# A change to a kernel

A Trainium2 kernel in Tile for eight cores. Each change is traced through the code before it is run; then its result is given, and at the end why.

## The inputs

From the reference program:

~~~python
kernel_name = 'mk_macaron_d1_jaxref_r8_043eac'
_drawn_inputs = setup_float32
def setup_float32(seed: int=0):
    np.random.seed(seed)
    _w = jnp.asarray
    def _L0_attn_setup():
        import jax, jax.numpy as jnp
        import numpy as np
        from jax import lax
        N_EMBD = 128
        N_HEAD = 16
        HEAD_DIM = N_EMBD // N_HEAD
        EPS = 1e-06
        B, T = (4, 256)
        def _feature_map(x):
            return jax.nn.elu(x) + 1.0
        key = jax.random.key(0)
        ks = jax.random.split(key, 5)
        scale = 1.0 / np.sqrt(N_EMBD)
        return {'x': jax.random.normal(ks[0], (B, T, N_EMBD), jnp.float32), 'W_attn': jax.random.normal(ks[1], (N_EMBD, 3 * N_EMBD), jnp.float32) * scale, 'b_attn': jax.random.normal(ks[2], (3 * N_EMBD,), jnp.float32) * 0.01, 'W_proj': jax.random.normal(ks[3], (N_EMBD, N_EMBD), jnp.float32) * scale, 'b_proj': jax.random.normal(ks[4], (N_EMBD,), jnp.float32) * 0.01}
    _L0_attn_in = _L0_attn_setup()
    def _L0_ffn_setup():
        import jax, jax.numpy as jnp
        import numpy as np
        B, S = (4, 64)
        H = 128
        I = 352
        E = 8
        K = 2
        IS = 176
        key = jax.random.key(0)
        ks = jax.random.split(key, 8)
        def init(k, shape, fan_in):
            return (jax.random.normal(k, shape, jnp.float32) / np.sqrt(fan_in)).astype(jnp.float32)
        return {'hidden_states': jax.random.normal(ks[0], (B, S, H), jnp.float32), 'gate_w': init(ks[1], (H, E), H), 'Wg': init(ks[2], (E, H, I), H), 'Wu': init(ks[3], (E, H, I), H), 'Wd': init(ks[4], (E, I, H), I), 'Sg': init(ks[5], (H, IS), H), 'Su': init(ks[6], (H, IS), H), 'Sd': init(ks[7], (IS, H), IS)}
    _L0_ffn_in = _L0_ffn_setup()
    _d = {'L0_attn_x': _L0_attn_in['x'], 'L0_attn_W_attn': _L0_attn_in['W_attn'], 'L0_attn_b_attn': _L0_attn_in['b_attn'], 'L0_attn_W_proj': _L0_attn_in['W_proj'], 'L0_attn_b_proj': _L0_attn_in['b_proj'], 'L0_ffn_gate_w': _L0_ffn_in['gate_w'], 'L0_ffn_Wg': _L0_ffn_in['Wg'], 'L0_ffn_Wu': _L0_ffn_in['Wu'], 'L0_ffn_Wd': _L0_ffn_in['Wd'], 'L0_ffn_Sg': _L0_ffn_in['Sg'], 'L0_ffn_Su': _L0_ffn_in['Su'], 'L0_ffn_Sd': _L0_ffn_in['Sd']}
    _x0 = _d['L0_attn_x']
    _d['L0_attn_x'] = jax.random.normal(jax.random.fold_in(jax.random.key(0), 1), (32, 256, 128), dtype=_x0.dtype)
    del _x0
    return _d
def setup_float32(seed=0):
    import zlib
    import numpy as np
    out = dict(_drawn_inputs(seed))
    spreads = {}
    factors = {'L0_attn_b_attn': 3.526, 'L0_attn_b_proj': 3.795}
    for name, (base, spread) in spreads.items():
        noise = np.random.default_rng([zlib.crc32(name.encode()), seed]).standard_normal(out[name].shape)
        drawn = base * np.exp(spread * noise) if base else spread * noise
        out[name] = jnp.asarray(drawn.astype(out[name].dtype))
    for name, factor in factors.items():
        out[name] = (out[name] * factor).astype(out[name].dtype)
    return out
def setup_inputs():
    return {k: jnp.asarray(v).astype(jnp.bfloat16) for k, v in setup_float32(0).items()}
~~~

## The kernel

This version passes the check below.

~~~python
from concourse import bass, mybir
F32 = mybir.dt.float32
BF = mybir.dt.bfloat16
ALU = mybir.AluOpType
ACT = mybir.ActivationFunctionType
AX = mybir.AxisListType
def input_shard_spec():
    return {"L0_attn_x": (("core_a", "core_b", "hbm"), None, None)}
def kernel(tc, ins, outs):
    nc = tc.nc
    out = outs[0]
    x_d = ins["L0_attn_x"]
    E, H, I = ins["L0_ffn_Wg"].shape
    IS = ins["L0_ffn_Sg"].shape[1]
    NTOK = x_d.shape[0] * x_d.shape[1]
    NT = NTOK // 128
    NB = NT // 2
    EI = E * I
    TOT = EI + IS
    NI = (TOT + 127) // 128
    NR = EI // 128
    PAD = NI * 128
    NS = NI // 2
    NH, HD = 16, 8
    from contextlib import ExitStack
    with ExitStack() as es:
        cst = es.enter_context(tc.tile_pool(name="cst", bufs=1))
        wk = es.enter_context(tc.tile_pool(name="wk", bufs=2))
        xp = es.enter_context(tc.tile_pool(name="xp", bufs=3))
        hp = es.enter_context(tc.tile_pool(name="hp", bufs=6))
        sgp = es.enter_context(tc.tile_pool(name="sgp", bufs=14))
        pg = es.enter_context(tc.tile_pool(name="pg", bufs=2, space=bass.MemoryType.PSUM))
        pu = es.enter_context(tc.tile_pool(name="pu", bufs=2, space=bass.MemoryType.PSUM))
        po = es.enter_context(tc.tile_pool(name="po", bufs=1, space=bass.MemoryType.PSUM))
        pm = es.enter_context(tc.tile_pool(name="pm", bufs=3, space=bass.MemoryType.PSUM))
        dr = es.enter_context(tc.tile_pool(name="dr", bufs=3, space=bass.MemoryType.DRAM))
        xb = cst.tile([128, NT, 128], BF, name="xb")
        xf = x_d[:, :, :].flatten_outer_dims().rearrange("(t p) h -> p t h", p=128)
        Wg = cst.tile([128, PAD], BF, name="Wg")
        Wu = cst.tile([128, PAD], BF, name="Wu")
        Wd = cst.tile([128, NI, 128], BF, name="Wd")
        gw = cst.tile([128, E], BF, name="gw")
        Wa = cst.tile([128, 3 * H], BF, name="Wa")
        Wp = cst.tile([128, H], BF, name="Wp")
        ba = cst.tile([128, 3 * H], BF, name="ba")
        bp = cst.tile([128, H], BF, name="bp")
        nc.sync.dma_start(out=xb[:, 0:2, :], in_=xf[:, 0:2, :])
        nc.scalar.dma_start(out=gw[:], in_=ins["L0_ffn_gate_w"][:, :])
        nc.sync.dma_start(out=xb[:, 2:NT, :], in_=xf[:, 2:NT, :])
        nc.scalar.dma_start(out=Wg[:, 0:EI].rearrange("h (e i) -> h e i", e=E),
                            in_=ins["L0_ffn_Wg"][:, :, :].rearrange("e h i -> h e i"))
        nc.sync.dma_start(out=Wu[:, 0:EI].rearrange("h (e i) -> h e i", e=E),
                          in_=ins["L0_ffn_Wu"][:, :, :].rearrange("e h i -> h e i"))
        nc.sync.dma_start(out=Wg[:, EI:TOT], in_=ins["L0_ffn_Sg"][:, :])
        nc.sync.dma_start(out=Wu[:, EI:TOT], in_=ins["L0_ffn_Su"][:, :])
        ident = cst.tile([128, 128], BF, name="ident")
        nc.gpsimd.memset(ident[:], 1.0)
        nc.gpsimd.affine_select(out=ident[:], in_=ident[:], pattern=[[-1, 128]], compare_op=ALU.is_equal,
                                fill=0.0, base=0, channel_multiplier=1)
        mhalf = cst.tile([128, 8], F32, name="mhalf")
        nc.gpsimd.memset(mhalf[:], -0.5)
        jmat = cst.tile([128, 128], BF, name="jmat")
        nc.vector.memset(jmat[:], 1.0 / 128)
        warm = cst.tile([128, 1], F32, name="warm")
        nc.scalar.activation(out=warm[:], in_=mhalf[:, 0:1], func=ACT.Silu)
        NCP = 3
        ccp = [cst.tile([128, 2, 128], BF, name=f"ccp{k}") for k in range(NCP)]
        for k in range(NCP):
            nc.vector.memset(ccp[k][:], 0.0)
        pgw = pm.tile([128, E], F32, name="pgw", tag="m")
        nc.tensor.matmul(pgw[:], jmat[:], gw[:], start=True, stop=True)
        gc = cst.tile([128, E], F32, name="gc")
        nc.vector.tensor_sub(out=gc[:], in0=gw[:], in1=pgw[:])
        gch = cst.tile([128, E], BF, name="gch")
        nc.vector.tensor_copy(out=gch[:], in_=gc[:])
        gcl = cst.tile([128, E], BF, name="gcl")
        nc.vector.tensor_sub(out=gcl[:], in0=gc[:], in1=gch[:])
        cross = {}
        for t in range(NR):
            e0, e1 = (128 * t) // I, (128 * t + 127) // I
            if e0 != e1:
                cross[t] = (e0, e1, e1 * I - 128 * t)
        cidx = {t: k for k, t in enumerate(cross)}
        Wx = cst.tile([128, max(1, len(cross)), 2, 128], BF, name="Wx")
        bd = cst.tile([128, NH], F32, name="bd")
        jm = cst.tile([128, 4], F32, name="jm")
        tri = cst.tile([128, 128], BF, name="tri")
        ones = cst.tile([128, 256], BF, name="ones")
        mone = cst.tile([128, 1], F32, name="mone")
        def late_setup():
            nc.vector.memset(Wx[:], 0.0)
            nc.vector.memset(Wg[:, TOT:PAD], 0.0)
            nc.vector.memset(Wu[:, TOT:PAD], 0.0)
            nc.vector.memset(Wd[:, NI - 1, :], 0.0)
            nc.vector.memset(ba[:], 0.0)
            nc.vector.memset(ba[32:33, 0:2 * H], 1.0)
            nc.vector.memset(bp[:], 0.0)
            nc.vector.memset(ones[:], 1.0)
            nc.vector.memset(mone[:], -1.0)
            nc.scalar.dma_start(out=Wd[:, 0:NR, :],
                                in_=ins["L0_ffn_Wd"][:, :, :].flatten_outer_dims().rearrange("(t p) h -> p t h", p=128))
            nc.sync.dma_start(out=Wd[:, NR, :], in_=ins["L0_ffn_Sd"][0:128, :])
            nc.sync.dma_start(out=Wd[0:IS - 128, NR + 1, :], in_=ins["L0_ffn_Sd"][128:IS, :])
            yield
            for k, (t, (e0, e1, sp)) in enumerate(cross.items()):
                nc.gpsimd.tensor_copy(out=Wx[:, k, 0, 0:sp], in_=Wu[:, 128 * t:128 * t + sp])
                nc.gpsimd.tensor_copy(out=Wx[:, k, 1, sp:128], in_=Wu[:, 128 * t + sp:128 * t + 128])
            yield
            nc.sync.dma_start(out=Wa[:], in_=ins["L0_attn_W_attn"][:, :])
            nc.sync.dma_start(out=Wp[:], in_=ins["L0_attn_W_proj"][:, :])
            nc.sync.dma_start(out=ba[0:1, :], in_=ins["L0_attn_b_attn"][:].rearrange("(o f) -> o f", o=1))
            nc.sync.dma_start(out=bp[0:1, :], in_=ins["L0_attn_b_proj"][:].rearrange("(o f) -> o f", o=1))
            nc.gpsimd.memset(tri[:], 1.0)
            nc.gpsimd.affine_select(out=tri[:], in_=tri[:], pattern=[[1, 128]], compare_op=ALU.is_ge,
                                    fill=0.0, base=0, channel_multiplier=-1)
            yield
            nc.gpsimd.memset(bd[:], 1.0)
            nc.gpsimd.affine_select(out=bd[:], in_=bd[:], pattern=[[-HD, NH]], compare_op=ALU.is_ge,
                                    fill=0.0, base=0, channel_multiplier=1)
            nc.gpsimd.affine_select(out=bd[:], in_=bd[:], pattern=[[HD, NH]], compare_op=ALU.is_ge,
                                    fill=0.0, base=HD - 1, channel_multiplier=-1)
            nc.vector.tensor_reduce(out=jm[:], in_=bd[:].rearrange("p (g j) -> p j g", j=4), op=ALU.add, axis=AX.X)
        X0 = [xb[:, 2 * b:2 * b + 2, :] for b in range(NB)]
        X1 = [cst.tile([128, 2, 128], F32, name=f"x1_{b}") for b in range(NB)]
        X2 = [cst.tile([128, 2, 128], F32, name=f"x2_{b}") for b in range(NB)]
        def stats(src):
            st = wk.tile([128, 2, 6], F32, name="st")
            mv = wk.tile([128, 2, 2], F32, name="mv")
            for i in range(2):
                nc.vector.bn_stats(out=st[:, i, :], in_=src[:, i, :])
            for i in range(2):
                nc.vector.bn_aggr(out=mv[:, i, :], in_=st[:, i, :])
            rs = wk.tile([128, 2], F32, name="rs")
            ve = wk.tile([128, 2], F32, name="ve")
            nc.vector.tensor_scalar_add(out=ve[:], in0=mv[:, :, 1], scalar1=1e-5)
            nc.gpsimd.tensor_tensor(out=rs[:], in0=ve[:], in1=mhalf[:, 0:2], op=ALU.pow)
            return mv, rs
        def apply_ln(eng, dst, src, mv, rs):
            for i in range(2):
                eng.tensor_scalar(out=dst[:, i, :], in0=src[:, i, :], scalar1=mv[:, i, 0:1],
                                  scalar2=rs[:, i:i + 1], op0=ALU.subtract, op1=ALU.mult)
        st_all = {}
        def stats_x(b0, b1):
            n = 2 * (b1 - b0)
            st = cst.tile([128, n, 6], F32, name=f"stx{b0}")
            mv = cst.tile([128, n, 2], F32, name=f"mvx{b0}")
            ve = cst.tile([128, n], F32, name=f"vex{b0}")
            rs = cst.tile([128, n], F32, name=f"rsx{b0}")
            for i in range(n):
                nc.vector.bn_stats(out=st[:, i, :], in_=xb[:, 2 * b0 + i, :])
            for i in range(n):
                nc.vector.bn_aggr(out=mv[:, i, :], in_=st[:, i, :])
            nc.vector.tensor_scalar_add(out=ve[:], in0=mv[:, :, 1], scalar1=1e-5)
            nc.gpsimd.tensor_tensor(out=rs[:], in0=ve[:], in1=mhalf[:, 0:n], op=ALU.pow)
            for b in range(b0, b1):
                k = 2 * (b - b0)
                st_all[b] = (mv[:, k:k + 2, :], rs[:, k:k + 2])
        npre = [0]
        def prep(src, raw, res, first=False, xst=None):
            mv, rs = stats(src) if xst is None else st_all[xst]
            yield
            hi = wk.tile([128, 2, 128], BF, name="hi")
            xT = xp.tile([128, 2, 256], BF, name="xT")
            if raw:
                pt = pm.tile([128, 2, 256], BF, name="pt", tag="m")
                for i in range(2):
                    nc.tensor.transpose(pt[:, 1, 128 * i:128 * i + 128], src[:, i, :], ident[:])
                apply_ln(nc.vector, hi, src, mv, rs)
                yield
                for i in range(2):
                    nc.tensor.transpose(pt[:, 0, 128 * i:128 * i + 128], hi[:, i, :], ident[:])
                nc.scalar.copy(out=xT[:], in_=pt[:])
                res["xT"] = xT
                yield
                pl = pm.tile([128, 2, E], F32, name="pl", tag="m")
                for i in range(2):
                    xs = xT[:, 1, 128 * i:128 * i + 128]
                    nc.tensor.matmul(pl[:, i, :], xs, gch[:], start=True, stop=False)
                    nc.tensor.matmul(pl[:, i, :], xs, gcl[:], start=False, stop=True)
            else:
                xn = wk.tile([128, 2, 128], F32, name="xn")
                apply_ln(nc.vector, xn, src, mv, rs)
                yield
                nc.gpsimd.tensor_copy(out=hi[:], in_=xn[:])
                lo = wk.tile([128, 2, 128], BF, name="lo")
                nc.gpsimd.tensor_sub(out=lo[:], in0=xn[:], in1=hi[:])
                yield
                pt = pm.tile([128, 2, 256], BF, name="pt", tag="m")
                for i in range(2):
                    nc.tensor.transpose(pt[:, 0, 128 * i:128 * i + 128], hi[:, i, :], ident[:])
                for i in range(2):
                    nc.tensor.transpose(pt[:, 1, 128 * i:128 * i + 128], lo[:, i, :], ident[:])
                nc.scalar.copy(out=xT[:], in_=pt[:])
                res["xT"] = xT
                yield
                pl = pm.tile([128, 2, E], F32, name="pl", tag="m")
                for i in range(2):
                    nc.tensor.matmul(pl[:, i, :], xT[:, 0, 128 * i:128 * i + 128], gw[:], start=True, stop=False)
                    nc.tensor.matmul(pl[:, i, :], xT[:, 1, 128 * i:128 * i + 128], gw[:], start=False, stop=True)
            mx = wk.tile([128, 2, 8], F32, name="mx")
            for i in range(2):
                nc.vector.max(out=mx[:, i, :], in_=pl[:, i, :])
            sm = wk.tile([128, 2, 1], F32, name="sm")
            nc.vector.tensor_add(out=sm[:], in0=mx[:, :, 0:1], in1=mx[:, :, 1:2])
            z = wk.tile([128, 2, E], F32, name="z")
            nc.vector.scalar_tensor_tensor(out=z[:], in0=sm[:].to_broadcast([128, 2, E]), scalar=-0.5, in1=pl[:],
                                           op0=ALU.mult, op1=ALU.add)
            mk = wk.tile([128, 2, E], F32, name="mk")
            nc.vector.tensor_tensor(out=mk[:], in0=pl[:], in1=mx[:, :, 1:2].to_broadcast([128, 2, E]), op=ALU.is_ge)
            th = wk.tile([128, 2, E], F32, name="th")
            if raw:
                for i in range(2):
                    nc.scalar.activation(out=th[:, i, :], in_=z[:, i, :], func=ACT.Tanh, scale=rs[:, i:i + 1])
            else:
                nc.scalar.activation(out=th[:], in_=z[:], func=ACT.Tanh)
            yield
            cc = ccp[npre[0] % NCP]
            npre[0] += 1
            nc.vector.scalar_tensor_tensor(out=cc[:, :, 0:E], in0=th[:], scalar=1.0, in1=mk[:], op0=ALU.add,
                                           op1=ALU.mult)
            yield
            pc = pm.tile([128, 256], BF, name="pc", tag="m")
            for i in range(2):
                nc.tensor.transpose(pc[:, 128 * i:128 * i + 128], cc[:, i, :], ident[:])
            cT = wk.tile([E, 256], BF, name="cT")
            nc.scalar.mul(out=cT[:], in_=pc[0:E, :], mul=0.5)
            cd = dr.tile([E, 256], BF, name="cd")
            nc.sync.dma_start(out=cd[:], in_=cT[:])
            cb = wk.tile([128, E, 256], BF, name="cb")
            nc.sync.dma_start(out=cb[:], in_=cd[:].partition_broadcast(128))
            yield
            xc = xp.tile([128, E, 256], BF, name="xc")
            res["xc"] = xc
            for e in range(E):
                eng = nc.gpsimd
                if first and e in (0, 1, 3, 5, 6):
                    eng = nc.vector
                eng.tensor_tensor(out=xc[:, e, :], in0=cb[:, e, :], in1=xT[:, 0, :], op=ALU.mult)
                if e % 2 == 1:
                    yield
        def attn(src, dst):
            mv, rs = stats(src)
            yield
            hi = wk.tile([128, 2, 128], BF, name="hia")
            apply_ln(nc.vector, hi, src, mv, rs)
            v1 = wk.tile([128, 2, NH, HD + 1], BF, name="v1")
            nc.gpsimd.memset(v1[:, :, :, HD:HD + 1], 1.0)
            yield
            pt = pm.tile([128, 256], BF, name="pta", tag="m")
            for i in range(2):
                nc.tensor.transpose(pt[:, 128 * i:128 * i + 128], hi[:, i, :], ident[:])
            xT = wk.tile([128, 256], BF, name="xTa")
            nc.scalar.copy(out=xT[:], in_=pt[:])
            yield
            pqk = pm.tile([128, 2, 256], F32, name="pqk", tag="m")
            for c in range(2):
                nc.tensor.matmul(pqk[:, c, :], Wa[:, 128 * c:128 * c + 128], xT[:], start=True, stop=False)
                nc.tensor.matmul(pqk[:, c, :], ba[:, 128 * c:128 * c + 128], ones[:], start=False, stop=True)
            ex = wk.tile([128, 2, 256], F32, name="ex")
            nc.scalar.activation(out=ex[:], in_=pqk[:], func=ACT.Exp, bias=mone[:])
            yield
            pv = pm.tile([128, 2, 128], F32, name="pv", tag="m")
            for i in range(2):
                nc.tensor.matmul(pv[:, i, :], xT[:, 128 * i:128 * i + 128], Wa[:, 256:384], start=True, stop=False)
                nc.tensor.matmul(pv[:, i, :], ones[:, 0:128], ba[:, 256:384], start=False, stop=True)
            phi = wk.tile([128, 2, 256], BF, name="phi")
            nc.vector.scalar_tensor_tensor(out=phi[:], in0=ex[:], scalar=1.0, in1=pqk[:], op0=ALU.min, op1=ALU.max)
            nc.scalar.copy(out=v1[:, :, :, 0:HD], in_=pv[:].rearrange("p i (h d) -> p i h d", h=NH))
            yield
            qm = wk.tile([128, 4, 256], BF, name="qm")
            for j in range(4):
                nc.vector.tensor_scalar_mul(out=qm[:, j, :], in0=phi[:, 0, :], scalar1=jm[:, j:j + 1])
            pk = pm.tile([128, 128], BF, name="pk", tag="m")
            nc.tensor.transpose(pk[:], phi[:, 1, 0:128], ident[:])
            kt = wk.tile([128, 128], BF, name="kt")
            nc.scalar.copy(out=kt[:], in_=pk[:])
            yield
            yb = wk.tile([128, 2, 128], BF, name="yb")
            kv = wk.tile([128, NH, HD + 1], BF, name="kv")
            def norm(py, i):
                dn = wk.tile([128, NH, 1], F32, name="dn")
                nc.vector.tensor_scalar_add(out=dn[:], in0=py[:, :, HD:HD + 1], scalar1=1e-6)
                rd = wk.tile([128, NH, 1], F32, name="rd")
                nc.vector.reciprocal(out=rd[:], in_=dn[:])
                nc.vector.tensor_tensor(out=yb[:, i, :].rearrange("p (h d) -> p h d", h=NH), in0=py[:, :, 0:HD],
                                        in1=rd[:].to_broadcast([128, NH, HD]), op=ALU.mult)
            for i in range(2):
                S = wk.tile([128, NH, 128], BF, name="S")
                for q0 in (0, 2):
                    pss = []
                    for q in (q0, q0 + 1):
                        ps = pm.tile([128, 4, 128], F32, name="ps", tag="m")
                        nc.tensor.matmul(ps[:], phi[32 * q:32 * q + 32, 1, 128 * i:128 * i + 128],
                                         qm[32 * q:32 * q + 32, :, 128 * i:128 * i + 128], start=True, stop=True)
                        pss.append(ps)
                    for q, ps in zip((q0, q0 + 1), pss):
                        sl = S[:, 4 * q:4 * q + 4, :]
                        if q % 2 == 0:
                            nc.vector.tensor_tensor(out=sl, in0=ps[:],
                                                    in1=tri[:].rearrange("p (o t) -> p o t", o=1).to_broadcast([128, 4, 128]),
                                                    op=ALU.mult)
                        else:
                            nc.scalar.copy(out=sl, in_=ps[:])
                            nc.gpsimd.affine_select(out=sl, in_=sl, pattern=[[0, 4], [1, 128]], compare_op=ALU.is_ge,
                                                    fill=0.0, base=0, channel_multiplier=-1)
                    yield
                    if i == 0 and q0 == 0:
                        pkv = pm.tile([128, NH, HD + 1], F32, name="pkv", tag="m")
                        nc.tensor.matmul(pkv[:], kt[:], v1[:, 0, :, :], start=True, stop=True)
                        nc.vector.tensor_tensor(out=kv[:], in0=pkv[:],
                                                in1=bd[:].rearrange("p (h o) -> p h o", o=1).to_broadcast([128, NH, HD + 1]),
                                                op=ALU.mult)
                        yield
                yield
                py = pm.tile([128, NH, HD + 1], F32, name="py", tag="m")
                for h in range(NH):
                    nc.tensor.matmul(py[:, h, :], S[:, h, :], v1[:, i, h, :], start=(h == 0), stop=(i == 0 and h == NH - 1),
                                     skip_group_check=True)
                if i == 1:
                    nc.tensor.matmul(py[:], phi[:, 0, 128:256], kv[:], start=False, stop=True, skip_group_check=True)
                norm(py, i)
                yield
            pyT = pm.tile([128, 256], BF, name="pyT", tag="m")
            for i in range(2):
                nc.tensor.transpose(pyT[:, 128 * i:128 * i + 128], yb[:, i, :], ident[:])
            yT = wk.tile([128, 256], BF, name="yT")
            nc.scalar.copy(out=yT[:], in_=pyT[:])
            yield
            pp = pm.tile([128, 2, 128], F32, name="pp", tag="m")
            for i in range(2):
                nc.tensor.matmul(pp[:, i, :], yT[:, 128 * i:128 * i + 128], Wp[:], start=True, stop=False)
                nc.tensor.matmul(pp[:, i, :], ones[:, 0:128], bp[:], start=False, stop=True)
            nc.vector.tensor_add(out=dst, in0=pp[:], in1=src)
        ob = [cst.tile([128, 2, 128], BF, name=f"ob{b}") for b in range(NB)]
        every = [cst.tile([128, 8, 2, 128], BF, name=f"ev{b}") for b in range(NB)]
        of = out[:, :, :].flatten_outer_dims().rearrange("(r t p) h -> p r t h", r=8, p=128)
        R1 = [{} for _ in range(NB)]
        R2 = [{} for _ in range(NB)]
        with tc.collective(replica_groups=[list(range(8))], shared_outs=[e[:] for e in every], sems=NB) as cc_:
            def send(b):
                cc_.remote_dma_broadcast_einops(every[b][:], ob[b][:], remote_sem=cc_.sems[b],
                                                repeat="R p t f -> S p R t f")
                cc_.wait_inc(cc_.sems[b], 16, acquire=[every[b][:]])
                for i in range(2):
                    nc.sync.dma_start(out=of[:, :, 2 * b + i, :], in_=every[b][:, :, i, :])
            slots = [(lay, b) for lay in (1, 2) for b in range(NB)]
            late = late_setup()
            jobs = [
                [late, 2, 2, 6],
                [prep(X0[1], True, R1[1], xst=1), 10, 0, 9],
                [prep(X0[2], True, R1[2], xst=2), 10, 8, 20],
                [prep(X0[3], True, R1[3], xst=3), 10, 20, 32],
                [attn(X1[0][:], X2[0][:]), 16, 15, 33],
                [prep(X2[0][:], False, R2[0]), 11, 34, 45],
                [attn(X1[1][:], X2[1][:]), 16, 27, 45],
                [prep(X2[1][:], False, R2[1]), 11, 46, 57],
                [attn(X1[2][:], X2[2][:]), 16, 39, 57],
                [prep(X2[2][:], False, R2[2]), 11, 58, 69],
                [attn(X1[3][:], X2[3][:]), 16, 51, 69],
                [prep(X2[3][:], False, R2[3]), 11, 70, 81],
            ]
            done = [0] * len(jobs)
            def side(s, upto=None):
                for k, (gen, n, s0, s1) in enumerate(jobs):
                    if s < s0:
                        continue
                    want = n if s >= s1 else (n * (s - s0 + 1)) // (s1 - s0 + 1)
                    while done[k] < want:
                        done[k] += 1
                        next(gen, None)
                    if s == s1:
                        for _ in gen:
                            pass
            stats_x(0, 1)
            for k, _ in enumerate(prep(X0[0], True, R1[0], first=True, xst=0)):
                if k in (2, 4):
                    next(late)
                if k == 2:
                    stats_x(1, NB)
            NSTEP = NS * len(slots)
            LAG = 2
            pend = []
            acc = [None]
            def down(job):
                s, hh = job
                slot, p = divmod(s, NS)
                lay, b = slots[slot]
                if p == 0:
                    acc[0] = po.tile([128, 2, 128], F32, name="acc")
                a = acc[0]
                for j in range(2):
                    t = 2 * p + j
                    for i in range(2):
                        nc.tensor.matmul(a[:, i, :], hh[:, j, 128 * i:128 * i + 128], Wd[:, t, :],
                                         start=(t == 0 and i == 0), stop=(t == NI - 1 and i == 1),
                                         skip_group_check=True)
                if p == NS - 1:
                    src, dst = (X0[b], X1[b][:]) if lay == 1 else (X2[b][:], ob[b][:])
                    nc.vector.scalar_tensor_tensor(out=dst, in0=a[:], scalar=0.5, in1=src, op0=ALU.mult, op1=ALU.add)
                    if lay == 2:
                        send(b)
            for s in range(NSTEP + LAG):
                if s < NSTEP:
                    slot, p = divmod(s, NS)
                    lay, b = slots[slot]
                    r = (R1 if lay == 1 else R2)[b]
                    xT, xc = r["xT"], r["xc"]
                    g = pg.tile([128, 2, 256], F32, name="g")
                    u = pu.tile([128, 2, 256], F32, name="u")
                    for j in range(2):
                        t = 2 * p + j
                        nc.tensor.matmul(g[:, j, :], Wg[:, 128 * t:128 * t + 128], xT[:, 0, :], start=True, stop=True)
                    sg = sgp.tile([128, 2, 256], BF, name="sg")
                    nc.scalar.activation(out=sg[:], in_=g[:], func=ACT.Silu)
                    for j in range(2):
                        t = 2 * p + j
                        if t in cross:
                            e0, e1, sp = cross[t]
                            nc.tensor.matmul(u[:, j, :], Wx[:, cidx[t], 0, :], xc[:, e0, :], start=True, stop=False)
                            nc.tensor.matmul(u[:, j, :], Wx[:, cidx[t], 1, :], xc[:, e1, :], start=False, stop=True)
                        else:
                            rhs = xT[:, 0, :] if t >= NR else xc[:, (128 * t) // I, :]
                            nc.tensor.matmul(u[:, j, :], Wu[:, 128 * t:128 * t + 128], rhs, start=True, stop=True)
                    hh = hp.tile([128, 2, 256], BF, name="hh")
                    nc.vector.tensor_tensor(out=hh[:], in0=u[:], in1=sg[:], op=ALU.mult)
                    pend.append((s, hh))
                    side(s)
                if s >= LAG:
                    down(pend.pop(0))
~~~

## The check

Each version is built for the chip and then run in the instruction-level simulator with its race detector on. The run must end, and the outputs must be finite and agree with the reference within bounds. A version can fail by a data race, a semaphore race, a deadlock, NaN or inf, wrong values, a read of memory that it has not written, or a refusal by the build. The simulator fills memory that was never written with NaN and refuses most reads of bytes that still belong to an earlier tile. Tile gives a tile its slot at its first write; tiles of one tag take their slots in the order in which the code first writes them, while other ready work may be reordered; a deadlock over slots is found when the kernel is built. The race detector takes semaphore waits and drains, with what follows from them, as order. Queue order serves between TensorE's matmuls and transposes, except in the row-tile case below; on another engine it does not order a compute instruction's write after an earlier compute instruction's read, whatever the distance. It also counts as data races, when nothing orders them, two engines on one PSUM bank and 32-partition quadrant, reads included; two matmuls from different row tiles of one tiling mode into one bank and quadrant; and two Pool instructions in which different Q7 cores both read or both write the same 16 partitions, the cores being counted from each operand's start partition. A wait on an engine's compute instruction covers its earlier compute instructions. Most reads of SBUF or PSUM bytes last written under another tensor's name are refused, padding included.

## Change 1, to the kernel above

~~~diff
--- before.py
+++ after.py
@@ -59,6 +59,8 @@
                                 fill=0.0, base=0, channel_multiplier=1)
         mhalf = cst.tile([128, 8], F32, name="mhalf")
         nc.gpsimd.memset(mhalf[:], -0.5)
+        identf = cst.tile([128, 128], F32, name="identf")
+        nc.vector.tensor_copy(out=identf[:], in_=ident[:])
         jmat = cst.tile([128, 128], BF, name="jmat")
         nc.vector.memset(jmat[:], 1.0 / 128)
         warm = cst.tile([128, 1], F32, name="warm")
@@ -101,11 +103,11 @@
                                 in_=ins["L0_ffn_Wd"][:, :, :].flatten_outer_dims().rearrange("(t p) h -> p t h", p=128))
             nc.sync.dma_start(out=Wd[:, NR, :], in_=ins["L0_ffn_Sd"][0:128, :])
             nc.sync.dma_start(out=Wd[0:IS - 128, NR + 1, :], in_=ins["L0_ffn_Sd"][128:IS, :])
-            yield
+            yield 2
             for k, (t, (e0, e1, sp)) in enumerate(cross.items()):
                 nc.gpsimd.tensor_copy(out=Wx[:, k, 0, 0:sp], in_=Wu[:, 128 * t:128 * t + sp])
                 nc.gpsimd.tensor_copy(out=Wx[:, k, 1, sp:128], in_=Wu[:, 128 * t + sp:128 * t + 128])
-            yield
+            yield 2
             nc.sync.dma_start(out=Wa[:], in_=ins["L0_attn_W_attn"][:, :])
             nc.sync.dma_start(out=Wp[:], in_=ins["L0_attn_W_proj"][:, :])
             nc.sync.dma_start(out=ba[0:1, :], in_=ins["L0_attn_b_attn"][:].rearrange("(o f) -> o f", o=1))
@@ -113,7 +115,7 @@
             nc.gpsimd.memset(tri[:], 1.0)
             nc.gpsimd.affine_select(out=tri[:], in_=tri[:], pattern=[[1, 128]], compare_op=ALU.is_ge,
                                     fill=0.0, base=0, channel_multiplier=-1)
-            yield
+            yield 2
             nc.gpsimd.memset(bd[:], 1.0)
             nc.gpsimd.affine_select(out=bd[:], in_=bd[:], pattern=[[-HD, NH]], compare_op=ALU.is_ge,
                                     fill=0.0, base=0, channel_multiplier=1)
@@ -157,46 +159,39 @@
                 st_all[b] = (mv[:, k:k + 2, :], rs[:, k:k + 2])
         npre = [0]
         def prep(src, raw, res, first=False, xst=None):
-            mv, rs = stats(src) if xst is None else st_all[xst]
-            yield
+            xT = xp.tile([128, 256], BF, name="xT")
+            res["xT"] = xT
             hi = wk.tile([128, 2, 128], BF, name="hi")
-            xT = xp.tile([128, 2, 256], BF, name="xT")
             if raw:
+                mv, rs = st_all[xst]
                 pt = pm.tile([128, 2, 256], BF, name="pt", tag="m")
+                xr = wk.tile([128, 256], BF, name="xr")
                 for i in range(2):
                     nc.tensor.transpose(pt[:, 1, 128 * i:128 * i + 128], src[:, i, :], ident[:])
+                nc.scalar.copy(out=xr[:], in_=pt[:, 1, :])
                 apply_ln(nc.vector, hi, src, mv, rs)
-                yield
+                yield 1
                 for i in range(2):
                     nc.tensor.transpose(pt[:, 0, 128 * i:128 * i + 128], hi[:, i, :], ident[:])
-                nc.scalar.copy(out=xT[:], in_=pt[:])
-                res["xT"] = xT
-                yield
+                nc.scalar.copy(out=xT[:], in_=pt[:, 0, :])
                 pl = pm.tile([128, 2, E], F32, name="pl", tag="m")
                 for i in range(2):
-                    xs = xT[:, 1, 128 * i:128 * i + 128]
+                    xs = xr[:, 128 * i:128 * i + 128]
                     nc.tensor.matmul(pl[:, i, :], xs, gch[:], start=True, stop=False)
                     nc.tensor.matmul(pl[:, i, :], xs, gcl[:], start=False, stop=True)
+                yield 1
             else:
-                xn = wk.tile([128, 2, 128], F32, name="xn")
-                apply_ln(nc.vector, xn, src, mv, rs)
-                yield
-                nc.gpsimd.tensor_copy(out=hi[:], in_=xn[:])
-                lo = wk.tile([128, 2, 128], BF, name="lo")
-                nc.gpsimd.tensor_sub(out=lo[:], in0=xn[:], in1=hi[:])
-                yield
-                pt = pm.tile([128, 2, 256], BF, name="pt", tag="m")
-                for i in range(2):
-                    nc.tensor.transpose(pt[:, 0, 128 * i:128 * i + 128], hi[:, i, :], ident[:])
-                for i in range(2):
-                    nc.tensor.transpose(pt[:, 1, 128 * i:128 * i + 128], lo[:, i, :], ident[:])
-                nc.scalar.copy(out=xT[:], in_=pt[:])
-                res["xT"] = xT
-                yield
+                pt = pm.tile([128, 256], F32, name="ptf", tag="m")
+                for i in range(2):
+                    nc.tensor.transpose(pt[:, 128 * i:128 * i + 128], src[:, i, :], identf[:])
+                xr = wk.tile([128, 256], F32, name="xrf")
+                nc.scalar.copy(out=xr[:], in_=pt[:])
+                mv, rs = stats(src)
+                yield 1
                 pl = pm.tile([128, 2, E], F32, name="pl", tag="m")
                 for i in range(2):
-                    nc.tensor.matmul(pl[:, i, :], xT[:, 0, 128 * i:128 * i + 128], gw[:], start=True, stop=False)
-                    nc.tensor.matmul(pl[:, i, :], xT[:, 1, 128 * i:128 * i + 128], gw[:], start=False, stop=True)
+                    nc.tensor.matmul(pl[:, i, :], xr[:, 128 * i:128 * i + 128], gc[:], start=True, stop=True)
+                yield 1
             mx = wk.tile([128, 2, 8], F32, name="mx")
             for i in range(2):
                 nc.vector.max(out=mx[:, i, :], in_=pl[:, i, :])
@@ -207,18 +202,23 @@
                                            op0=ALU.mult, op1=ALU.add)
             mk = wk.tile([128, 2, E], F32, name="mk")
             nc.vector.tensor_tensor(out=mk[:], in0=pl[:], in1=mx[:, :, 1:2].to_broadcast([128, 2, E]), op=ALU.is_ge)
+            yield 1
             th = wk.tile([128, 2, E], F32, name="th")
-            if raw:
-                for i in range(2):
-                    nc.scalar.activation(out=th[:, i, :], in_=z[:, i, :], func=ACT.Tanh, scale=rs[:, i:i + 1])
-            else:
-                nc.scalar.activation(out=th[:], in_=z[:], func=ACT.Tanh)
-            yield
+            for i in range(2):
+                nc.scalar.activation(out=th[:, i, :], in_=z[:, i, :], func=ACT.Tanh, scale=rs[:, i:i + 1])
+            if not raw:
+                apply_ln(nc.vector, hi, src, mv, rs)
+            yield 1
             cc = ccp[npre[0] % NCP]
             npre[0] += 1
             nc.vector.scalar_tensor_tensor(out=cc[:, :, 0:E], in0=th[:], scalar=1.0, in1=mk[:], op0=ALU.add,
                                            op1=ALU.mult)
-            yield
+            if not raw:
+                pt2 = pm.tile([128, 256], BF, name="pt2", tag="m")
+                for i in range(2):
+                    nc.tensor.transpose(pt2[:, 128 * i:128 * i + 128], hi[:, i, :], ident[:])
+                nc.scalar.copy(out=xT[:], in_=pt2[:])
+            yield 1
             pc = pm.tile([128, 256], BF, name="pc", tag="m")
             for i in range(2):
                 nc.tensor.transpose(pc[:, 128 * i:128 * i + 128], cc[:, i, :], ident[:])
@@ -228,55 +228,88 @@
             nc.sync.dma_start(out=cd[:], in_=cT[:])
             cb = wk.tile([128, E, 256], BF, name="cb")
             nc.sync.dma_start(out=cb[:], in_=cd[:].partition_broadcast(128))
-            yield
+            yield 5
             xc = xp.tile([128, E, 256], BF, name="xc")
             res["xc"] = xc
             for e in range(E):
                 eng = nc.gpsimd
                 if first and e in (0, 1, 3, 5, 6):
                     eng = nc.vector
-                eng.tensor_tensor(out=xc[:, e, :], in0=cb[:, e, :], in1=xT[:, 0, :], op=ALU.mult)
-                if e % 2 == 1:
-                    yield
+                eng.tensor_tensor(out=xc[:, e, :], in0=cb[:, e, :], in1=xT[:], op=ALU.mult)
+                yield 1
         def attn(src, dst):
             mv, rs = stats(src)
-            yield
+            v1 = wk.tile([128, 2, NH, HD + 1], BF, name="v1")
+            nc.gpsimd.memset(v1[:, :, :, HD:HD + 1], 1.0)
+            yield 2
             hi = wk.tile([128, 2, 128], BF, name="hia")
             apply_ln(nc.vector, hi, src, mv, rs)
-            v1 = wk.tile([128, 2, NH, HD + 1], BF, name="v1")
-            nc.gpsimd.memset(v1[:, :, :, HD:HD + 1], 1.0)
-            yield
+            yield 1
             pt = pm.tile([128, 256], BF, name="pta", tag="m")
             for i in range(2):
                 nc.tensor.transpose(pt[:, 128 * i:128 * i + 128], hi[:, i, :], ident[:])
             xT = wk.tile([128, 256], BF, name="xTa")
             nc.scalar.copy(out=xT[:], in_=pt[:])
-            yield
+            yield 1
             pqk = pm.tile([128, 2, 256], F32, name="pqk", tag="m")
             for c in range(2):
                 nc.tensor.matmul(pqk[:, c, :], Wa[:, 128 * c:128 * c + 128], xT[:], start=True, stop=False)
                 nc.tensor.matmul(pqk[:, c, :], ba[:, 128 * c:128 * c + 128], ones[:], start=False, stop=True)
             ex = wk.tile([128, 2, 256], F32, name="ex")
             nc.scalar.activation(out=ex[:], in_=pqk[:], func=ACT.Exp, bias=mone[:])
-            yield
+            yield 1
             pv = pm.tile([128, 2, 128], F32, name="pv", tag="m")
             for i in range(2):
                 nc.tensor.matmul(pv[:, i, :], xT[:, 128 * i:128 * i + 128], Wa[:, 256:384], start=True, stop=False)
                 nc.tensor.matmul(pv[:, i, :], ones[:, 0:128], ba[:, 256:384], start=False, stop=True)
+            nc.scalar.copy(out=v1[:, :, :, 0:HD], in_=pv[:].rearrange("p i (h d) -> p i h d", h=NH))
+            yield 2
             phi = wk.tile([128, 2, 256], BF, name="phi")
             nc.vector.scalar_tensor_tensor(out=phi[:], in0=ex[:], scalar=1.0, in1=pqk[:], op0=ALU.min, op1=ALU.max)
-            nc.scalar.copy(out=v1[:, :, :, 0:HD], in_=pv[:].rearrange("p i (h d) -> p i h d", h=NH))
-            yield
+            yield 1
             qm = wk.tile([128, 4, 256], BF, name="qm")
-            for j in range(4):
+            for j in range(2):
                 nc.vector.tensor_scalar_mul(out=qm[:, j, :], in0=phi[:, 0, :], scalar1=jm[:, j:j + 1])
             pk = pm.tile([128, 128], BF, name="pk", tag="m")
             nc.tensor.transpose(pk[:], phi[:, 1, 0:128], ident[:])
             kt = wk.tile([128, 128], BF, name="kt")
             nc.scalar.copy(out=kt[:], in_=pk[:])
-            yield
+            yield 1
+            for j in range(2, 4):
+                nc.vector.tensor_scalar_mul(out=qm[:, j, :], in0=phi[:, 0, :], scalar1=jm[:, j:j + 1])
+            pkv = pm.tile([128, NH, HD + 1], F32, name="pkv", tag="m")
+            nc.tensor.matmul(pkv[:], kt[:], v1[:, 0, :, :], start=True, stop=True)
+            kv = wk.tile([128, NH, HD + 1], BF, name="kv")
+            nc.vector.tensor_tensor(out=kv[:], in0=pkv[:],
+                                    in1=bd[:].rearrange("p (h o) -> p h o", o=1).to_broadcast([128, NH, HD + 1]),
+                                    op=ALU.mult)
+            yield 1
             yb = wk.tile([128, 2, 128], BF, name="yb")
-            kv = wk.tile([128, NH, HD + 1], BF, name="kv")
+            def scores(S, i, q0):
+                pss = []
+                for q in (q0, q0 + 1):
+                    ps = pm.tile([128, 4, 128], F32, name="ps", tag="m")
+                    nc.tensor.matmul(ps[:], phi[32 * q:32 * q + 32, 1, 128 * i:128 * i + 128],
+                                     qm[32 * q:32 * q + 32, :, 128 * i:128 * i + 128], start=True, stop=True)
+                    pss.append(ps)
+                for q, ps in zip((q0, q0 + 1), pss):
+                    sl = S[:, 4 * q:4 * q + 4, :]
+                    if q % 2 == 0:
+                        nc.vector.tensor_tensor(out=sl, in0=ps[:],
+                                                in1=tri[:].rearrange("p (o t) -> p o t", o=1).to_broadcast([128, 4, 128]),
+                                                op=ALU.mult)
+                    else:
+                        nc.scalar.copy(out=sl, in_=ps[:])
+                        nc.gpsimd.affine_select(out=sl, in_=sl, pattern=[[0, 4], [1, 128]], compare_op=ALU.is_ge,
+                                                fill=0.0, base=0, channel_multiplier=-1)
+            def mm2(S, i):
+                py = pm.tile([128, NH, HD + 1], F32, name="py", tag="m")
+                for h in range(NH):
+                    nc.tensor.matmul(py[:, h, :], S[:, h, :], v1[:, i, h, :], start=(h == 0), stop=(i == 0 and h == NH - 1),
+                                     skip_group_check=True)
+                if i == 1:
+                    nc.tensor.matmul(py[:], phi[:, 0, 128:256], kv[:], start=False, stop=True, skip_group_check=True)
+                return py
             def norm(py, i):
                 dn = wk.tile([128, NH, 1], F32, name="dn")
                 nc.vector.tensor_scalar_add(out=dn[:], in0=py[:, :, HD:HD + 1], scalar1=1e-6)
@@ -284,48 +317,28 @@
                 nc.vector.reciprocal(out=rd[:], in_=dn[:])
                 nc.vector.tensor_tensor(out=yb[:, i, :].rearrange("p (h d) -> p h d", h=NH), in0=py[:, :, 0:HD],
                                         in1=rd[:].to_broadcast([128, NH, HD]), op=ALU.mult)
-            for i in range(2):
-                S = wk.tile([128, NH, 128], BF, name="S")
-                for q0 in (0, 2):
-                    pss = []
-                    for q in (q0, q0 + 1):
-                        ps = pm.tile([128, 4, 128], F32, name="ps", tag="m")
-                        nc.tensor.matmul(ps[:], phi[32 * q:32 * q + 32, 1, 128 * i:128 * i + 128],
-                                         qm[32 * q:32 * q + 32, :, 128 * i:128 * i + 128], start=True, stop=True)
-                        pss.append(ps)
-                    for q, ps in zip((q0, q0 + 1), pss):
-                        sl = S[:, 4 * q:4 * q + 4, :]
-                        if q % 2 == 0:
-                            nc.vector.tensor_tensor(out=sl, in0=ps[:],
-                                                    in1=tri[:].rearrange("p (o t) -> p o t", o=1).to_broadcast([128, 4, 128]),
-                                                    op=ALU.mult)
-                        else:
-                            nc.scalar.copy(out=sl, in_=ps[:])
-                            nc.gpsimd.affine_select(out=sl, in_=sl, pattern=[[0, 4], [1, 128]], compare_op=ALU.is_ge,
-                                                    fill=0.0, base=0, channel_multiplier=-1)
-                    yield
-                    if i == 0 and q0 == 0:
-                        pkv = pm.tile([128, NH, HD + 1], F32, name="pkv", tag="m")
-                        nc.tensor.matmul(pkv[:], kt[:], v1[:, 0, :, :], start=True, stop=True)
-                        nc.vector.tensor_tensor(out=kv[:], in0=pkv[:],
-                                                in1=bd[:].rearrange("p (h o) -> p h o", o=1).to_broadcast([128, NH, HD + 1]),
-                                                op=ALU.mult)
-                        yield
-                yield
-                py = pm.tile([128, NH, HD + 1], F32, name="py", tag="m")
-                for h in range(NH):
-                    nc.tensor.matmul(py[:, h, :], S[:, h, :], v1[:, i, h, :], start=(h == 0), stop=(i == 0 and h == NH - 1),
-                                     skip_group_check=True)
-                if i == 1:
-                    nc.tensor.matmul(py[:], phi[:, 0, 128:256], kv[:], start=False, stop=True, skip_group_check=True)
-                norm(py, i)
-                yield
+            S0 = wk.tile([128, NH, 128], BF, name="S")
+            S1 = wk.tile([128, NH, 128], BF, name="S")
+            scores(S0, 0, 0)
+            yield 1
+            scores(S0, 0, 2)
+            yield 1
+            scores(S1, 1, 0)
+            yield 1
+            py0 = mm2(S0, 0)
+            norm(py0, 0)
+            yield 1
+            scores(S1, 1, 2)
+            yield 2
+            py1 = mm2(S1, 1)
+            norm(py1, 1)
+            yield 2
             pyT = pm.tile([128, 256], BF, name="pyT", tag="m")
             for i in range(2):
                 nc.tensor.transpose(pyT[:, 128 * i:128 * i + 128], yb[:, i, :], ident[:])
             yT = wk.tile([128, 256], BF, name="yT")
             nc.scalar.copy(out=yT[:], in_=pyT[:])
-            yield
+            yield 1
             pp = pm.tile([128, 2, 128], F32, name="pp", tag="m")
             for i in range(2):
                 nc.tensor.matmul(pp[:, i, :], yT[:, 128 * i:128 * i + 128], Wp[:], start=True, stop=False)
@@ -340,49 +353,68 @@
             def send(b):
                 cc_.remote_dma_broadcast_einops(every[b][:], ob[b][:], remote_sem=cc_.sems[b],
                                                 repeat="R p t f -> S p R t f")
+            def store(b):
                 cc_.wait_inc(cc_.sems[b], 16, acquire=[every[b][:]])
                 for i in range(2):
                     nc.sync.dma_start(out=of[:, :, 2 * b + i, :], in_=every[b][:, :, i, :])
             slots = [(lay, b) for lay in (1, 2) for b in range(NB)]
-            late = late_setup()
-            jobs = [
-                [late, 2, 2, 6],
-                [prep(X0[1], True, R1[1], xst=1), 10, 0, 9],
-                [prep(X0[2], True, R1[2], xst=2), 10, 8, 20],
-                [prep(X0[3], True, R1[3], xst=3), 10, 20, 32],
-                [attn(X1[0][:], X2[0][:]), 16, 15, 33],
-                [prep(X2[0][:], False, R2[0]), 11, 34, 45],
-                [attn(X1[1][:], X2[1][:]), 16, 27, 45],
-                [prep(X2[1][:], False, R2[1]), 11, 46, 57],
-                [attn(X1[2][:], X2[2][:]), 16, 39, 57],
-                [prep(X2[2][:], False, R2[2]), 11, 58, 69],
-                [attn(X1[3][:], X2[3][:]), 16, 51, 69],
-                [prep(X2[3][:], False, R2[3]), 11, 70, 81],
-            ]
-            done = [0] * len(jobs)
-            def side(s, upto=None):
-                for k, (gen, n, s0, s1) in enumerate(jobs):
-                    if s < s0:
-                        continue
-                    want = n if s >= s1 else (n * (s - s0 + 1)) // (s1 - s0 + 1)
-                    while done[k] < want:
-                        done[k] += 1
-                        next(gen, None)
-                    if s == s1:
-                        for _ in gen:
-                            pass
-            stats_x(0, 1)
-            for k, _ in enumerate(prep(X0[0], True, R1[0], first=True, xst=0)):
-                if k in (2, 4):
-                    next(late)
-                if k == 2:
-                    stats_x(1, NB)
             NSTEP = NS * len(slots)
             LAG = 2
-            pend = []
+            late = late_setup()
+            jobs = [[2, late], [0, prep(X0[1], True, R1[1], xst=1)], [8, prep(X0[2], True, R1[2], xst=2)],
+                    [20, prep(X0[3], True, R1[3], xst=3)]]
+            for b in range(NB):
+                def chain(b=b):
+                    yield from attn(X1[b][:], X2[b][:])
+                    yield 1
+                    yield from prep(X2[b][:], False, R2[b])
+                jobs.append([NS * (b + 1) + LAG + 1, chain()])
+            def side(s):
+                for job in jobs:
+                    while job[0] is not None and job[0] <= s:
+                        w = next(job[1], None)
+                        job[0] = None if w is None else job[0] + w
+                if s == 80:
+                    store(0)
+                    store(1)
+                if s == 90:
+                    store(2)
             acc = [None]
-            def down(job):
-                s, hh = job
+            SG = {}
+            HH = {}
+            def gate(s):
+                slot, p = divmod(s, NS)
+                lay, b = slots[slot]
+                xT = (R1 if lay == 1 else R2)[b]["xT"]
+                g = pg.tile([128, 2, 256], F32, name="g")
+                for j in range(2):
+                    t = 2 * p + j
+                    nc.tensor.matmul(g[:, j, :], Wg[:, 128 * t:128 * t + 128], xT[:], start=True, stop=True)
+                sg = sgp.tile([128, 2, 256], BF, name="sg")
+                nc.scalar.activation(out=sg[:], in_=g[:], func=ACT.Silu)
+                SG[s] = sg
+            def up(s):
+                slot, p = divmod(s, NS)
+                lay, b = slots[slot]
+                r = (R1 if lay == 1 else R2)[b]
+                xT, xc = r["xT"], r["xc"]
+                u = pu.tile([128, 2, 256], F32, name="u")
+                for j in range(2):
+                    t = 2 * p + j
+                    if t in cross:
+                        e0, e1, sp = cross[t]
+                        nc.tensor.matmul(u[:, j, :], Wx[:, cidx[t], 0, :], xc[:, e0, :], start=True, stop=False)
+                        nc.tensor.matmul(u[:, j, :], Wx[:, cidx[t], 1, :], xc[:, e1, :], start=False, stop=True)
+                    else:
+                        rhs = xT[:] if t >= NR else xc[:, (128 * t) // I, :]
+                        nc.tensor.matmul(u[:, j, :], Wu[:, 128 * t:128 * t + 128], rhs, start=True, stop=True)
+                return u
+            def mul(s, u):
+                hh = hp.tile([128, 2, 256], BF, name="hh")
+                nc.vector.tensor_tensor(out=hh[:], in0=u[:], in1=SG.pop(s)[:], op=ALU.mult)
+                HH[s] = hh
+            def down(s):
+                hh = HH.pop(s)
                 slot, p = divmod(s, NS)
                 lay, b = slots[slot]
                 if p == 0:
@@ -399,31 +431,29 @@
                     nc.vector.scalar_tensor_tensor(out=dst, in0=a[:], scalar=0.5, in1=src, op0=ALU.mult, op1=ALU.add)
                     if lay == 2:
                         send(b)
-            for s in range(NSTEP + LAG):
-                if s < NSTEP:
-                    slot, p = divmod(s, NS)
-                    lay, b = slots[slot]
-                    r = (R1 if lay == 1 else R2)[b]
-                    xT, xc = r["xT"], r["xc"]
-                    g = pg.tile([128, 2, 256], F32, name="g")
-                    u = pu.tile([128, 2, 256], F32, name="u")
-                    for j in range(2):
-                        t = 2 * p + j
-                        nc.tensor.matmul(g[:, j, :], Wg[:, 128 * t:128 * t + 128], xT[:, 0, :], start=True, stop=True)
-                    sg = sgp.tile([128, 2, 256], BF, name="sg")
-                    nc.scalar.activation(out=sg[:], in_=g[:], func=ACT.Silu)
-                    for j in range(2):
-                        t = 2 * p + j
-                        if t in cross:
-                            e0, e1, sp = cross[t]
-                            nc.tensor.matmul(u[:, j, :], Wx[:, cidx[t], 0, :], xc[:, e0, :], start=True, stop=False)
-                            nc.tensor.matmul(u[:, j, :], Wx[:, cidx[t], 1, :], xc[:, e1, :], start=False, stop=True)
-                        else:
-                            rhs = xT[:, 0, :] if t >= NR else xc[:, (128 * t) // I, :]
-                            nc.tensor.matmul(u[:, j, :], Wu[:, 128 * t:128 * t + 128], rhs, start=True, stop=True)
-                    hh = hp.tile([128, 2, 256], BF, name="hh")
-                    nc.vector.tensor_tensor(out=hh[:], in0=u[:], in1=sg[:], op=ALU.mult)
-                    pend.append((s, hh))
-                    side(s)
-                if s >= LAG:
-                    down(pend.pop(0))
+            ET = mybir.EngineType
+            with tc.manual_schedule(engines={ET.PE, ET.Activation, ET.DVE, ET.Pool, ET.SP}):
+                stats_x(0, 1)
+                gs = 0
+                first = prep(X0[0], True, R1[0], first=True, xst=0)
+                for k, w in enumerate(first):
+                    if k == 1:
+                        stats_x(1, NB)
+                        next(late)
+                    if k == 5:
+                        next(late)
+                        while gs < 10:
+                            gate(gs)
+                            gs += 1
+                for s in range(NSTEP + LAG):
+                    if s < NSTEP:
+                        lead = max(0, 11 - s // 4)
+                        while gs <= min(s + lead, NSTEP - 1):
+                            gate(gs)
+                            gs += 1
+                        u = up(s)
+                        side(s)
+                        mul(s, u)
+                    if s >= LAG:
+                        down(s - LAG)
+                store(NB - 1)
~~~

### Trace

1. Hunks in order.
- `identf`: a new F32 [128,128] tile in `cst`, 512 bytes per partition, copied on VectorE from `ident`.
- `late_setup`: the yields now carry step counts.
- `prep`: `xT` shrinks to [128,256]. The raw path gains `xr`. The non-raw path gains `ptf`, `xrf`, fp32 transposes, `gc` as fp32 moving operand, and a late `pt2`. Tanh takes `rs` as its scale in both paths.
- `attn`: the same tiles, re-segmented. `pkv` moves ahead of the scores, and `S0`, `S1` share tag "S".
- `send` is split into `send` and `store`.
- `jobs`/`side`: start steps plus yielded delays.
- The step body splits into `gate`, `up`, `mul`, `down`.
- The main loop runs gates ahead by `lead`, inside `tc.manual_schedule` over the five engines.

2. Constants. EI = 8·352 = 2816, NR = 22, TOT = 2992, NI = 24, PAD = 3072, NS = 12. Each core has 4·256 tokens, so NT = 8 and NB = 4. There are 8 slots, so NSTEP = 96.

3. Is `identf` sound? `ident` is filled on Pool by `memset` and `affine_select` before the copy, and the copy covers all of `identf`. The fp32 transpose has fp32 source, identity and `ptf`. The Trainium skill gives a transpose the input's dtype in PSUM, so those agree. `ptf` is 1 KiB, inside one bank. No fault.

4. Is the non-raw router the same mathematics? `gc` is `gw` minus its column mean, so `src @ gc` times `rs` equals LN(src) @ gw. Top-2 selection is unchanged by the positive `rs`, and Tanh with `scale=rs[:, i:i + 1]` restores the scale. Values agree.

5. First prep, by segment. k=0 follows `apply_ln`, k=1 follows `pl`, k=2 `mk`, k=3 `th`, k=4 `cc`, k=5 the `cb` DMA. At k=1 `next(late)` zeroes the padding and issues the Wd loads. At k=5 the `Wx` copies go in, then gates 0 to 9. Those read `R1[0]["xT"]`, written by `nc.scalar.copy(out=xT[:], in_=pt[:, 0, :])` between k=0 and k=1, and `Wg`, loaded earlier. In order.

6. Main loop, s=0. `lead = max(0, 11 - 0)` = 11, so gates 10 and 11 run, both of slot 0. `up(0)` follows, reading xc of the first prep, which has run to its end. Then `side(0)`: the job `[0, prep(X0[1], True, R1[1], xst=1)]` has 0 <= 0 and is advanced once. That segment sets `res["xT"] = xT`, transposes the raw source, copies `xr`, applies LN to `hi`, and stops at `yield 1`. The job's step becomes 1, and 1 <= 0 is false, so it stops there. `xT` of batch 1 has no write yet.

7. s=1. `lead` is 11 - 1//4 = 11, and `while gs <= min(s + lead, NSTEP - 1)` admits 12. Does `gate(12)` stay in slot 0? `divmod(12, 12)` is (1, 0), so lay=1, b=1. It fetches `R1[1]["xT"]`; the key exists, so Python raises nothing. It then issues `nc.tensor.matmul(g[:, j, :], Wg[...], xT[:], ...)` for t=0 and t=1.

8. Who writes that `xT` first? Only the second segment of prep(X0[1]): the transposes of `hi` into `pt[:, 0, ...]`, then `nc.scalar.copy(out=xT[:], in_=pt[:, 0, :])`. That segment runs in `side(1)`, which stands after both the gate loop and `up(1)` in the body. So the read is traced ahead of the first write of its tile. Dependencies follow traced order, so the copy would become a write after that read rather than its producer. Nor can reordering rescue it: the matmul would have to follow a write that the dependency places after it. Could another line have filled this tile? `xT = xp.tile(...)` is a fresh tile for this call, and the raw branch has that single write. The finding stands on every schedule.

9. Do later slots repeat it? Gate 24 needs s + 11 - s//4 >= 24, first at s=17; prep(X0[2]) starts at 8 and writes `xT` at 9. Gate 36 comes at s=33, with the write at 21. From s=44 the lead is 0, so gate 48 comes at s=48. Chain 0 starts at 15; attn's delays sum to 19 and one more precedes prep, which starts at 35 and writes `xT` through `pt2` at 39. Each further chain shifts by 12, as do the slots. Only gate 12 is early.

10. xc against `up`. Batch 1: delays 1·5 + 5 put expert 0 at side(10), expert 7 at side(17); up(12) needs expert 0, and up(23) at p=11 uses t=22, 23, which read `xT`. Chain 0: expert 0 at 45, expert 7 at 52; up(48) needs expert 0, and p=5 at s=53 reaches expert 4. In order.

11. Slots. `sgp` has 14; at most 12 `sg` tiles are open before `mul` pops one. `pm` has 3: `pl` of chain b is written at 36+12b and read at 37+12b, where chain b is served before the next chain's scores; between them stands only `pkv`. Two banks remain for the pair of `ps`. With slots taken as they fall free, no cycle appears; how the manual schedule picks slots is not printed.

12. Stores. `send(0)` is at s=61, `send(1)` at 73, `send(2)` at 85, `send(3)` at 97; stores stand at 80, 80, 90 and after the loop. Each has its own semaphore and `every` tile. Consistent.

13. Weighing. The one certain fault is `gate(12)` at s=1, reading the second block's `xT` before `side(1)` first writes it. The tile has neither contents nor, by the first-write rule, a slot. The expected report is a read of unwritten memory. A scheduler that stalls on the slotless tile would show a deadlock instead, and NaN would be the result if the read were allowed through. The forecast is the unwritten read.

Verdict before the run: it reads memory that it has not written, or goes out of bounds (chance of passing: 4 in 100).

### Result

The version read memory that it had not written, or went out of bounds.

~~~text
concourse.bass_interp.WorkerFailure: Worker process crashed during simulation: 1 (exit code 1), 2 (exit code 1), 3 (exit code 1), 4 (exit code 1), 5 (exit code 1), 6 (exit code 1), 7 (exit code 1), 8 (exit code 1)
Worker 1 raised RuntimeError: Attempt to read data for sbuf tensor xT_354 (id: 79) accessed memory that's uninitialized
(The other workers' errors are in this exception's `raised`, and on stderr.)
~~~

## Trying a fix

Step 8 found this fault. The xT of the message, xT_354, is most likely the second block's tile, as gate(12) at s=1 is the only early reader (step 9). Gate 12 must follow side(1), so no lead above 10 is allowed at s=1; capping it there leaves the job order alone.

~~~diff
--- before.py
+++ after.py
@@ -448,5 +448,5 @@
                 for s in range(NSTEP + LAG):
                     if s < NSTEP:
-                        lead = max(0, 11 - s // 4)
+                        lead = max(0, min(10, 11 - s // 4))
                         while gs <= min(s + lead, NSTEP - 1):
                             gate(gs)
~~~

Gates 10, 11 and 12 now come at s=0, 1 and 2, and side(1) writes the second xT before gate 12; from s=4 the lead is as before. Fewer sg tiles are open, so sgp holds. The risk is what the early stop hid: at s=20 the tiles pqk, pt and pv fill all three pm slots, which works if slots are taken from a free pool but not in strict rotation, and the stores inside the manual schedule have not yet run. Chance of passing: 84 in 100.

The patched version passed the check.

The run confirms the cap on `lead`: the patched version passed in the simulator and was not run on a chip. The patch cures the fault by putting gate 12 after `side(1)`. It gives up only one gate of lead at steps 0 to 3, and everything else in the change stays. The slot and store risks of the forecast did not show; no run tested those hunks alone. No other place needs mending.

## Why change 1 failed

The memory that a matmul such as `gate(12)`'s multiplies must be written before it is read; the printed check and message give that rule. Dependencies are taken in the order in which the code issues the accesses, so a copy issued after the matmul cannot serve as its producer. Before the change each step issued only its own gate, and a block's `prep` had run to its end by then.

A chip would be harmed too (not run): the matmul would multiply whatever bytes lay there, and the result feeds `sg` and `hh`.

The trace in hindsight. The forecast was right. Steps 6 to 9 decided it, and they hold when recounted.

The build yielded a program and the simulator reached the read, so the deadlock that step 13 offered as an alternative did not occur. Step 11 rested on an unseen slot choice and left out `pqk`, held from its write to `phi` three steps later. The patched version, with the same tags and jobs, settles that doubt.

To carry over. When work is hoisted ahead by a lead count beside generators that publish a tile's handle before filling it, compute for each block's first hoisted read the step at which it is issued and the step of the tile's first write; where the two steps are equal, the order inside the loop body decides. A key already in the dictionary does not show that the tile is written.
